# A change to a kernel

A Trainium2 kernel in Tile. Each change is traced through the code before it is run; then its result is given, and at the end why.

## The reference

~~~python
import numpy as np
import jax
import jax.numpy as jnp
def _softmax(x, axis=-1):
    return jax.nn.softmax(x, axis=axis)
def _gelu(x):
    return jax.nn.gelu(x, approximate=True)
def _silu(x):
    return jax.nn.silu(x)
def _sigmoid(x):
    return jax.nn.sigmoid(x)
def _layernorm(x, axis=-1, eps=1e-5):
    m = jnp.mean(x, axis=axis, keepdims=True)
    v = jnp.var(x, axis=axis, keepdims=True)
    return (x - m) / jnp.sqrt(v + eps)
def _scatter_add(tgt, idx, src, axis=0):
    return tgt.at[idx].add(src)
def _segment_sum(src, seg, n):
    return jax.ops.segment_sum(src, seg, n)
kernel_name = 'mk_adj_preln_d2_adj_256_2c36fb'
def setup_inputs(seed: int = 0):
    np.random.seed(seed)
    _w = jnp.asarray
    def _rec_inputs():
        import jax
        import jax.numpy as jnp
        _gk = jax.random.key(seed)
        x = -0.0005207 + 1.001 * jax.random.normal(jax.random.fold_in(_gk, 1), (16, 1024, 256), jnp.float32)
        _a = jax.random.bernoulli(jax.random.fold_in(_gk, 2), 0.015625, (16, 1024, 1024))
        _a = jnp.logical_or(_a, jnp.swapaxes(_a, -1, -2))
        _a = jnp.logical_or(_a, jnp.eye(1024, dtype=bool))
        adj = _a.astype(jnp.int32)
        return x, adj
    x, adj = _rec_inputs()
    def _L0_gnn_setup():
        import jax, jax.numpy as jnp
        import numpy as np
        B, N, D, H = (4, 2048, 256, 8)
        HD = D // H
        DFF = 4 * D
        EPS = 1e-05
        def layer_norm(x, gamma, beta):
            mu = jnp.mean(x, axis=-1, keepdims=True)
            var = jnp.mean(jnp.square(x - mu), axis=-1, keepdims=True)
            return (x - mu) * jax.lax.rsqrt(var + EPS) * gamma + beta
        key = jax.random.key(seed)
        ks = jax.random.split(key, 10)
        x = jax.random.normal(ks[0], (B, N, D), dtype=jnp.float32)
        adj = jax.random.randint(ks[1], (B, N, N), 0, 2).astype(jnp.int32)
        idx = jnp.arange(N)
        adj = adj.at[:, idx, idx].set(1)
        gamma1 = 1.0 + 0.02 * jax.random.normal(ks[2], (D,), dtype=jnp.float32)
        beta1 = 0.02 * jax.random.normal(ks[3], (D,), dtype=jnp.float32)
        gamma2 = 1.0 + 0.02 * jax.random.normal(ks[4], (D,), dtype=jnp.float32)
        beta2 = 0.02 * jax.random.normal(ks[5], (D,), dtype=jnp.float32)
        W1 = 0.02 * jax.random.normal(ks[6], (D, DFF), dtype=jnp.float32)
        b1 = 0.01 * jax.random.normal(ks[7], (DFF,), dtype=jnp.float32)
        W2 = 0.02 * jax.random.normal(ks[8], (DFF, D), dtype=jnp.float32)
        b2 = 0.01 * jax.random.normal(ks[9], (D,), dtype=jnp.float32)
        return {'x': x, 'adj_matrix': adj, 'gamma1': gamma1, 'beta1': beta1, 'gamma2': gamma2, 'beta2': beta2, 'W1': W1, 'b1': b1, 'W2': W2, 'b2': b2}
    _L0_gnn_all = _L0_gnn_setup()
    _L0_gnn_in = {k: v for k, v in _L0_gnn_all.items() if k in ('gamma1', 'beta1', 'gamma2', 'beta2', 'W1', 'b1', 'W2', 'b2', )}
    del _L0_gnn_all
    def _L1_gnn_setup():
        import jax, jax.numpy as jnp
        import numpy as np
        B, N, F_IN, F_OUT = (1, 8192, 256, 256)
        ALPHA = 0.2
        NEG_INF = -9000000000000000.0
        key = jax.random.key(seed)
        ks = jax.random.split(key, 8)
        feat = jax.random.normal(ks[0], (B, N, F_IN), dtype=jnp.float32)
        adj = jax.random.randint(ks[1], (B, N, N), 0, 2, dtype=jnp.int32)
        s = 1.414 * (6.0 / (F_IN + F_OUT)) ** 0.5
        W = jax.random.uniform(ks[2], (F_IN, F_OUT), minval=-s, maxval=s, dtype=jnp.float32)
        a_1 = jax.random.normal(ks[3], (F_OUT, 1), dtype=jnp.float32) * 0.1
        a_2 = jax.random.normal(ks[4], (F_OUT, 1), dtype=jnp.float32) * 0.1
        a_12 = jax.random.normal(ks[5], (F_OUT, F_OUT), dtype=jnp.float32) * (1.0 / F_OUT ** 0.5)
        W_1 = jax.random.uniform(ks[6], (F_IN, F_OUT), minval=-s, maxval=s, dtype=jnp.float32)
        W_2 = jax.random.uniform(ks[7], (F_IN, F_OUT), minval=-s, maxval=s, dtype=jnp.float32)
        return {'feat': feat, 'adj': adj, 'W': W, 'a_1': a_1, 'a_2': a_2, 'a_12': a_12, 'W_1': W_1, 'W_2': W_2}
    _L1_gnn_all = _L1_gnn_setup()
    _L1_gnn_in = {k: v for k, v in _L1_gnn_all.items() if k in ('W', 'a_1', 'a_2', 'a_12', 'W_1', 'W_2', )}
    del _L1_gnn_all
    return {
        "x": x,
        "adj": adj,
        "L0_gnn_gamma1": _L0_gnn_in["gamma1"],
        "L0_gnn_beta1": _L0_gnn_in["beta1"],
        "L0_gnn_gamma2": _L0_gnn_in["gamma2"],
        "L0_gnn_beta2": _L0_gnn_in["beta2"],
        "L0_gnn_W1": _L0_gnn_in["W1"],
        "L0_gnn_b1": _L0_gnn_in["b1"],
        "L0_gnn_W2": _L0_gnn_in["W2"],
        "L0_gnn_b2": _L0_gnn_in["b2"],
        "L1_gnn_W": _L1_gnn_in["W"],
        "L1_gnn_a_1": _L1_gnn_in["a_1"],
        "L1_gnn_a_2": _L1_gnn_in["a_2"],
        "L1_gnn_a_12": _L1_gnn_in["a_12"],
        "L1_gnn_W_1": _L1_gnn_in["W_1"],
        "L1_gnn_W_2": _L1_gnn_in["W_2"],
    }
def reference(x, adj, L0_gnn_gamma1, L0_gnn_beta1, L0_gnn_gamma2, L0_gnn_beta2, L0_gnn_W1, L0_gnn_b1, L0_gnn_W2, L0_gnn_b2, L1_gnn_W, L1_gnn_a_1, L1_gnn_a_2, L1_gnn_a_12, L1_gnn_W_1, L1_gnn_W_2):
    import jax
    import jax.numpy as jnp
    def _L0_gnn_ref(x, adj_matrix, gamma1, beta1, gamma2, beta2, W1, b1, W2, b2):
        import jax, jax.numpy as jnp
        import numpy as np
        B, N, D, H = (4, 2048, 256, 8)
        HD = D // H
        DFF = 4 * D
        EPS = 1e-05
        def layer_norm(x, gamma, beta):
            mu = jnp.mean(x, axis=-1, keepdims=True)
            var = jnp.mean(jnp.square(x - mu), axis=-1, keepdims=True)
            return (x - mu) * jax.lax.rsqrt(var + EPS) * gamma + beta
        b_, n_, d_ = x.shape
        normed = layer_norm(x, gamma1, beta1)
        qkv = normed.reshape(b_, n_, H, HD).transpose(0, 2, 1, 3)
        scale = 1.0 / jnp.sqrt(jnp.asarray(HD, dtype=x.dtype))
        scores = jnp.einsum('bhqd,bhkd->bhqk', qkv, qkv) * scale
        mask = adj_matrix[:, None, :, :] > 0
        masked = jnp.where(mask, scores, -jnp.inf)
        attn = jax.nn.softmax(masked, axis=-1)
        out = jnp.einsum('bhqk,bhkd->bhqd', attn, qkv)
        out = out.transpose(0, 2, 1, 3).reshape(b_, n_, d_)
        x = x + out
        y = layer_norm(x, gamma2, beta2)
        mlp = jax.nn.gelu(y @ W1 + b1, approximate=False) @ W2 + b2
        return x + mlp
    def _L1_gnn_ref(feat, adj, W, a_1, a_2, a_12, W_1, W_2):
        import jax, jax.numpy as jnp
        import numpy as np
        B, N, F_IN, F_OUT = (1, 8192, 256, 256)
        ALPHA = 0.2
        NEG_INF = -9000000000000000.0
        h = jnp.matmul(feat, W)
        Ax = jnp.matmul(h, a_1)
        Ay = jnp.matmul(h, a_2)
        A_xy = jnp.matmul(jnp.matmul(h, a_12), jnp.swapaxes(h, 1, 2))
        logits = jnp.swapaxes(Ax, 1, 2) + Ay + A_xy
        e = jax.nn.leaky_relu(logits, negative_slope=ALPHA)
        e = jnp.where(adj > 0, e, NEG_INF)
        attention = jax.nn.softmax(e, axis=-1)
        h_prime = jnp.matmul(attention, feat)
        h_out = jnp.matmul(feat, W_1) + jnp.matmul(h_prime, W_2)
        return jax.nn.elu(h_out)
    h = jnp.maximum(_layernorm(x, axis=-1), 0.0)
    x = x + _L0_gnn_ref(h, adj, L0_gnn_gamma1, L0_gnn_beta1, L0_gnn_gamma2, L0_gnn_beta2, L0_gnn_W1, L0_gnn_b1, L0_gnn_W2, L0_gnn_b2)
    h = jnp.maximum(_layernorm(x, axis=-1), 0.0)
    x = x + _L1_gnn_ref(h, adj, L1_gnn_W, L1_gnn_a_1, L1_gnn_a_2, L1_gnn_a_12, L1_gnn_W_1, L1_gnn_W_2)
    return x
~~~

## The kernel

This version passes the check below. Parts that the changes do not touch are left out, as marked.

~~~python
import math
from contextlib import ExitStack
import concourse.bass as bass
import concourse.tile as tile
from concourse import mybir
from concourse.masks import make_identity
from concourse._compat import with_exitstack
F32 = mybir.dt.float32
BF16 = mybir.dt.bfloat16
I32 = mybir.dt.int32
AF = mybir.ActivationFunctionType
ALU = mybir.AluOpType
P = 128
EPS = 1e-5
NEG = -(2.0**53)
ALPHA = 0.2
@with_exitstack
def general_path(
    ctx: ExitStack,
    tc: tile.TileContext,
    x: bass.AP,
    adj: bass.AP,
# ... lines 23 to 37 left out
):
    nc = tc.nc
    B, N, D = x.shape
    DFF = W1.shape[1]
    H, HD = 8, D // 8
    SLOT = 64
    NT = N // P
    NPAIR = H // 2
    DC = D // P
    FC = DFF // P
    QW = 512
    NQH = N // QW
    TPH = QW // P
    SCALE = 1.0 / math.sqrt(HD)
    const = ctx.enter_context(tc.tile_pool(name="const", bufs=1))
    xp = ctx.enter_context(tc.tile_pool(name="xp", bufs=2))
    adjp = ctx.enter_context(tc.tile_pool(name="adjp", bufs=2))
    mqp = ctx.enter_context(tc.tile_pool(name="mqp", bufs=NT + 2))
    mkp = ctx.enter_context(tc.tile_pool(name="mkp", bufs=NT))
    bigp = ctx.enter_context(tc.tile_pool(name="bigp", bufs=3))
    midp = ctx.enter_context(tc.tile_pool(name="midp", bufs=5))
    rowp = ctx.enter_context(tc.tile_pool(name="rowp", bufs=5))
    tmpp = ctx.enter_context(tc.tile_pool(name="tmpp", bufs=2))
    smallp = ctx.enter_context(tc.tile_pool(name="smallp", bufs=3))
    psc = ctx.enter_context(tc.tile_pool(name="psc", bufs=3, space=bass.MemoryType.PSUM))
    psm = ctx.enter_context(tc.tile_pool(name="psm", bufs=2, space=bass.MemoryType.PSUM))
    def sc_tile(name):
        return psc.tile([P, 2, QW], F32, tag="sc", name=name)
    def ps_tile(shape, name, dtype=F32):
        return psm.tile(shape, dtype, tag="ps", name=name)
    def load_x():
        xt = xp.tile([P, NT, D], F32, tag="x", name=f"x_{b}")
        nc.sync.dma_start(xt, x[bass.ds(bi, 1)].rearrange("o (t p) d -> p (o t) d", p=P))
        return xt
    def load_mask(t):
        a = adjp.tile([P, N], I32, tag="adj", name=f"adj_{b}_{t}")
        nc.sync.dma_start(a, adj[bass.ds(bi, 1), t * P : (t + 1) * P, :].rearrange("o p k -> p (o k)"))
        m = mqp.tile([P, N], BF16, tag="mq", name=f"mq_{b}_{t}")
        nc.vector.tensor_scalar(m, a, 0.0, NEG, op0=ALU.is_le, op1=ALU.mult)
        return m
    ident = const.tile([P, P], F32, name="ident")
    make_identity(nc, ident)
    identb = const.tile([P, P], BF16, name="identb")
    nc.vector.tensor_copy(identb, ident)
    mhalf = const.tile([P, NT], F32, name="mhalf")
    nc.gpsimd.memset(mhalf, -0.5)
    def broadcast_row(src, name):
        t = const.tile([P, D], F32, name=name)
        nc.scalar.dma_start(t, bass.AP(tensor=src.tensor, offset=src.offset, ap=[[0, P], [1, D]]))
        return t
    def columns(src, n, name):
        t = const.tile([P, n], F32, name=name)
        nc.scalar.dma_start(t, bass.AP(tensor=src.tensor, offset=src.offset, ap=[[1, P], [P, n]]))
        return t
    def weight(src, name):
        k, n = src.shape
        t = const.tile([P, k // P, n], F32, name=name)
        nc.scalar.dma_start(t, src.rearrange("(c p) n -> p c n", p=P))
        return t
# ... lines 97 to 105 left out
    w2 = weight(W2, "w2")
# ... lines 107 to 110 left out
    def norm_stats(src, nt, name):
        st = smallp.tile([P, nt, nc.vector.BN_STATS_DIM], F32, tag="st", name=f"st_{name}")
        mv = smallp.tile([P, nt, nc.vector.BN_AGGR_DIM], F32, tag="mv", name=f"mv_{name}")
        for t in range(nt):
            nc.vector.bn_stats(st[:, t, :], src[:, t, :])
            nc.vector.bn_aggr(mv[:, t, :], st[:, t, :])
        ve = smallp.tile([P, nt], F32, tag="ve", name=f"ve_{name}")
        nc.vector.tensor_scalar_add(ve, mv[:, :, 1], EPS)
        rs = smallp.tile([P, nt], F32, tag="rs", name=f"rs_{name}")
        nc.gpsimd.tensor_tensor(rs, ve, mhalf[:, :nt], op=ALU.pow)
        return mv, rs
    def normalize(dst, src, mv, rs, t):
        nc.vector.tensor_scalar(
            dst, src, mv[:, t, 0:1], rs[:, t : t + 1], op0=ALU.subtract, op1=ALU.mult
        )
    b = 0
    with tc.For_i(0, B, 1) as bi:
# ... lines 128 to 130 left out
        h = midp.tile([P, NT, D], F32, tag="mid", name=f"h_{b}")
# ... lines 132 to 134 left out
        va = bigp.tile([P, NT, H, SLOT], F32, tag="big", name=f"va_{b}")
# ... lines 136 to 138 left out
        kT = bigp.tile([P, NPAIR, N], F32, tag="big", name=f"kT_{b}")
        for t in range(NT):
            nrm = tmpp.tile([P, D], F32, tag="w1", bufs=4, name=f"nrm_{b}_{t}")
# ... lines 142 to 154 left out
        qT = bigp.tile([P, NPAIR, N], F32, tag="big", name=f"qT_{b}")
        for t in range(NT):
            mx = smallp.tile([P, H], F32, tag="mx", name=f"mx_{b}_{t}")
# ... lines 158 to 181 left out
            bad = smallp.tile([P, H], F32, tag="bad", name=f"bad_{b}_{t}")
            nc.vector.tensor_scalar(bad, mx, 1.0e23, 0.0, op0=ALU.mult, op1=ALU.mult)
            qa = tmpp.tile([P, H, SLOT], F32, tag="w2", name=f"qa_{b}_{t}")
# ... lines 185 to 193 left out
        for kt in range(NT):
# ... lines 195 to 197 left out
            m = mkp.tile([P, N], BF16, tag="mk", name=f"mk_{b}_{kt}")
            nc.scalar.copy(m, pt.rearrange("p t q -> p (t q)"))
            mk.append(m)
        def scores(pr, qh, kt):
            sc = sc_tile(f"s2_{b}_{pr}_{qh}_{kt}")
            qs = slice(qh * QW, (qh + 1) * QW)
            for j in range(2):
                nc.tensor.matmul(sc[:, j, :], identb, mk[kt][:, qs], start=True, stop=False)
            for j in range(2):
                r = j * SLOT
                nc.tensor.matmul(
                    sc[:, j, :],
                    kT[r : r + HD + 1, pr, kt * P : (kt + 1) * P],
                    qT[r : r + HD + 1, pr, qs],
                    start=False,
                    stop=True,
                )
            e = rowp.tile([P, 2, QW], F32, tag="row", name=f"e_{b}_{pr}_{qh}_{kt}")
            nc.scalar.activation(e, sc, AF.Exp, scale=SCALE)
            return e
        o_ps = {}
        def weigh(pr, qh, kt, e):
            if kt == 0:
                o_ps[pr, qh] = ps_tile([P, QW], f"o_{b}_{pr}_{qh}")
            o = o_ps[pr, qh]
            for j in range(2):
                nc.tensor.matmul(
                    o[j * SLOT : (j + 1) * SLOT, :],
                    va[:, kt, 2 * pr + j, :],
                    e[:, j, :],
                    start=(kt == 0),
                    stop=(kt == NT - 1),
                )
            if kt < NT - 1:
                return
            os = tmpp.tile([P, QW], F32, tag="w2", name=f"os_{b}_{pr}_{qh}")
            nc.vector.tensor_copy(os, o)
            pt = ps_tile([P, TPH, 2, SLOT], f"pto_{b}_{pr}_{qh}")
            for t in range(TPH):
                nc.tensor.transpose(
                    pt[:, t].rearrange("p j s -> p (j s)"), os[:, t * P : (t + 1) * P], ident
                )
            rl = smallp.tile([P, TPH, 2], F32, tag="rl", name=f"rl_{b}_{pr}_{qh}")
            nc.vector.reciprocal(rl, pt[:, :, :, HD])
            ot = tmpp.tile([P, TPH, 2, HD], F32, tag="w1", bufs=4, name=f"ot_{b}_{pr}_{qh}")
            nc.vector.tensor_mul(
                ot, pt[:, :, :, :HD], rl.unsqueeze(3).to_broadcast([P, TPH, 2, HD])
            )
            hs = h[:, qh * TPH : (qh + 1) * TPH, pr * 2 * HD : (pr + 1) * 2 * HD]
            nc.gpsimd.tensor_add(hs, hs, ot.rearrange("p t j d -> p t (j d)"))
        units = [(pr, qh, kt) for pr in range(NPAIR) for qh in range(NQH) for kt in range(NT)]
        before = None
# ... lines 250 to 256 left out
        for qh in range(NQH):
            y = rowp.tile([P, TPH, D], F32, tag="row", name=f"y_{b}_{qh}")
            yT = midp.tile([P, DC, QW], F32, tag="mid", name=f"yT_{b}_{qh}")
            for t in range(TPH):
                normalize(y[:, t, :], h[:, qh * TPH + t, :], mv, rs, qh * TPH + t)
            for dc in range(DC):
                pt = ps_tile([P, TPH, P], f"pty_{b}_{qh}_{dc}")
                for t in range(TPH):
                    nc.tensor.transpose(pt[:, t, :], y[:, t, dc * P : (dc + 1) * P], ident)
# ... lines 266 to 273 left out
            for t in range(qh * TPH, (qh + 1) * TPH):
                nc.gpsimd.tensor_add(h[:, t, :], h[:, t, :], b2r)
                nc.gpsimd.tensor_add(xt[:, t, :], xt[:, t, :], h[:, t, :])
            hid = bigp.tile([P, FC, QW], F32, tag="big", name=f"hid_{b}_{qh}")
            for f0 in range(0, FC, 2):
# ... lines 279 to 291 left out
            for t in range(TPH):
                po = ps_tile([P, D], f"po_{b}_{qh}_{t}")
                for f in range(FC):
                    nc.tensor.matmul(
                        po,
                        hid[:, f, t * P : (t + 1) * P],
                        w2[:, f, :],
                        start=(f == 0),
                        stop=(f == FC - 1),
# ... lines 301 to 304 left out
        fT = midp.tile([P, DC, N], F32, tag="mid", name=f"fT_{b}")
        for qh in range(NQH):
            ft = rowp.tile([P, TPH, D], F32, tag="row", name=f"ft_{b}_{qh}")
            for t in range(TPH):
                normalize(ft[:, t, :], xt[:, qh * TPH + t, :], mv, rs, qh * TPH + t)
            for dc in range(DC):
                pt = ps_tile([P, TPH, P], f"ptf_{b}_{qh}_{dc}")
                for t in range(TPH):
                    nc.tensor.transpose(pt[:, t, :], ft[:, t, dc * P : (dc + 1) * P], ident)
# ... lines 314 to 316 left out
        hT = midp.tile([P, DC, N], F32, tag="mid", name=f"hT_{b}")
        tT = midp.tile([P, DC, N], F32, tag="mid", name=f"tT_{b}")
        def project(dst, wt, src, name, bias=None):
            for oc in range(DC):
                pp = sc_tile(f"{name}_{b}_{oc}")
                for dc in range(DC):
                    for qh in range(NQH):
                        nc.tensor.matmul(
                            pp[:, qh, :],
                            wt[:, dc, oc * P : (oc + 1) * P],
                            src[:, dc, qh * QW : (qh + 1) * QW],
                            start=(dc == 0),
                            stop=(dc == DC - 1),
                        )
                pf = pp.rearrange("p c q -> p (c q)")
                if bias is None:
                    nc.scalar.copy(dst[:, oc, :], pf)
                else:
                    nc.vector.tensor_scalar_add(dst[:, oc, :], pf, bias[:, oc : oc + 1])
        project(hT, wl, fT, "phT")
        project(tT, wa, hT, "ptT", a1c)
        pay = ps_tile([P, NT], f"pay_{b}")
        for t in range(NT):
            for dc in range(DC):
# ... lines 341 to 347 left out
        ay = smallp.tile([P, NT], F32, tag="ay", name=f"ay_{b}")
        nc.vector.tensor_copy(ay, pay)
        gw = midp.tile([P, NT, D], F32, tag="mid", name=f"gw_{b}")
        for t0 in range(0, NT, 2):
            pg = ps_tile([P, 2, D], f"pg_{b}_{t0}")
            for t in range(t0, t0 + 2):
                for dc in range(DC):
# ... lines 355 to 362 left out
        def logits(t):
# ... lines 364 to 373 left out
            e = rowp.tile([P, N], F32, tag="row", name=f"e1_{b}_{t}")
# ... lines 375 to 377 left out
            m1 = smallp.tile([P, 3], F32, tag="m1", name=f"m1_{b}_{t}")
# ... lines 379 to 386 left out
            l1 = smallp.tile([P, 2], F32, tag="l1", name=f"l1_{b}_{t}")
            nc.scalar.activation(e, e, AF.Exp, bias=m1[:, 2:3], accum_out=l1[:, 0:1])
            nc.vector.reciprocal(l1[:, 1:2], l1[:, 0:1])
            return e, l1
        def attend(t, e, l1):
            pt = sc_tile(f"ptp_{b}_{t}").rearrange("p c (k q) -> p (c k) q", q=P)
            for kt in range(NT):
                nc.tensor.transpose(pt[:, kt, :], e[:, kt * P : (kt + 1) * P], ident)
            pT = rowp.tile([P, NT, P], F32, tag="row", name=f"pT_{b}_{t}")
            nc.scalar.copy(pT[:, : NT // 2], pt[:, : NT // 2])
            nc.vector.tensor_copy(pT[:, NT // 2 :], pt[:, NT // 2 :])
            pf = ps_tile([P, D], f"pf_{b}_{t}")
            for dc in range(DC):
                nc.tensor.matmul(
# ... lines 401 to 406 left out
            z = tmpp.tile([P, D], F32, tag="w1", bufs=4, name=f"z_{b}_{t}")
            nc.scalar.copy(z, pf)
            pa = ps_tile([P, D], f"pa_{b}_{t}")
            for kt in range(NT):
                nc.tensor.matmul(
# ... lines 412 to 414 left out
            en = tmpp.tile([P, D], F32, tag="w1", bufs=4, name=f"en_{b}_{t}")
# ... lines 416 to 418 left out
            nc.vector.scalar_tensor_tensor(z, z, 0.0, en, op0=ALU.max, op1=ALU.add)
            nc.gpsimd.tensor_add(z, z, xt[:, t, :])
            nc.sync.dma_start(out[bass.ds(bi, 1), t * P : (t + 1) * P, :].rearrange("o p d -> p (o d)"), z)
        before = None
        for t in range(NT):
# ... lines 424 to 449 left out
):
    nc = tc.nc
    B, N, D = x.shape
    DFF = W1.shape[1]
    H, HD = 8, D // 8
    GH = 4
    NG = H // GH
    NT = N // P
    DC = D // P
    FC = DFF // P
    QW = 512
    NQH = N // QW
    TPH = QW // P
    CW = 256
    NCH = N // CW
    TPC = CW // P
    SCALE = 1.0 / math.sqrt(HD)
    pool = lambda name, bufs, **kw: ctx.enter_context(tc.tile_pool(name=name, bufs=bufs, **kw))
    const = pool("const", 1)
    xap = pool("xap", 2)
    xbp = pool("xbp", NT + 2)
    adjp = pool("adjp", 2)
    mqp = pool("mqp", 2)
    mkp = pool("mkp", 2)
    hp = pool("hp", 2)
    vp = pool("vp", 2)
    midp = pool("midp", 3)
    ep = pool("ep", 4)
    lp1 = pool("lp1", 2)
    tmpp = pool("tmpp", 2)
    smallp = pool("smallp", 3)
    psc = pool("psc", 1, space=bass.MemoryType.PSUM)
    pso = pool("pso", 1, space=bass.MemoryType.PSUM)
    psm = pool("psm", 2, space=bass.MemoryType.PSUM)
    def ps_tile(shape, name, dtype=F32):
        return psm.tile(shape, dtype, tag="ps", name=name)
    def load_mask(b, t, tag, bufs):
        m = mqp.tile([P, N], BF16, tag=tag, bufs=bufs, name=f"{tag}_{b}_{t}")
        for c in range(0, N, QW):
            a = adjp.tile([P, QW], I32, tag="adj", name=f"adj_{tag}_{b}_{t}_{c}")
            nc.sync.dma_start(a, adj[b, t * P : (t + 1) * P, c : c + QW])
            nc.vector.tensor_scalar(m[:, c : c + QW], a, 0.0, NEG, op0=ALU.is_le, op1=ALU.mult)
        return m
    ident = const.tile([P, P], F32, name="ident")
    make_identity(nc, ident)
    identb = const.tile([P, P], BF16, name="identb")
    nc.vector.tensor_copy(identb, ident)
    ones = const.tile([P, HD], F32, name="ones")
    nc.gpsimd.memset(ones, 1.0)
    mhalf = const.tile([P, NT], F32, name="mhalf")
    nc.gpsimd.memset(mhalf, -0.5)
    def broadcast_row(src, name):
        t = const.tile([P, D], F32, name=name)
        nc.scalar.dma_start(t, bass.AP(tensor=src.tensor, offset=src.offset, ap=[[0, P], [1, D]]))
        return t
    def columns(src, n, name):
        t = const.tile([P, n], F32, name=name)
        nc.scalar.dma_start(t, bass.AP(tensor=src.tensor, offset=src.offset, ap=[[1, P], [P, n]]))
        return t
    def weight(src, name, pad=0):
        k, n = src.shape
        t = const.tile([P, k // P, n + pad], F32, name=name)
        nc.scalar.dma_start(t[:, :, :n], src.rearrange("(c p) n -> p c n", p=P))
        return t
    g1 = broadcast_row(gamma1, "g1")
    be1 = broadcast_row(beta1, "be1")
# ... lines 516 to 521 left out
    w1 = weight(W1, "w1")
    w2 = weight(W2, "w2")
    wo1 = weight(W_1, "wo1")
    wo2 = weight(W_2, "wo2", pad=2)
    wm = const.tile([P, DC, D], F32, name="wm")
    w_a1 = const.tile([P, DC], F32, name="w_a1")
    def staged(src, name):
        t = ep.tile([P, DC, D], F32, tag="e", name=name)
        nc.scalar.dma_start(t, src.rearrange("(c p) n -> p c n", p=P))
        return t
    def transposed(src, name):
        dst = ep.tile([P, DC, D], F32, tag="e", name=name)
        for oc in range(DC):
            pt = ps_tile([P, DC, P], f"p_{name}_{oc}")
            for ic in range(DC):
                nc.tensor.transpose(pt[:, ic, :], src[:, ic, oc * P : (oc + 1) * P], ident)
            nc.vector.tensor_copy(dst[:, oc, :], pt.rearrange("p c q -> p (c q)"))
        return dst
    def product(dst, lhs, rhs, n, name):
        for oc in range(DC):
            pp = ps_tile([P, n], f"p_{name}_{oc}")
            for kc in range(DC):
                nc.tensor.matmul(
                    pp,
                    lhs[:, kc, oc * P : (oc + 1) * P],
                    rhs[:, kc, :n],
                    start=(kc == 0),
                    stop=(kc == DC - 1),
                )
            nc.vector.tensor_copy(dst[:, oc, :], pp)
    wT = transposed(staged(W, "wl"), "wT")
    waT = transposed(staged(a_12, "wa"), "waT")
    wb = ep.tile([P, DC, D], F32, tag="e", name="wb")
# ... lines 555 to 557 left out
    product(wo2[:, :, D : D + 1], wT, a2c.unsqueeze(2), 1, "w_a2")
    nc.gpsimd.memset(wo2[:, :, D + 1 : D + 2], 0.0)
    def norm_stats(srcs, name):
        nt = len(srcs)
        st = smallp.tile([P, nt, nc.vector.BN_STATS_DIM], F32, tag="st", name=f"st_{name}")
        mv = smallp.tile([P, nt, nc.vector.BN_AGGR_DIM], F32, tag="mv", name=f"mv_{name}")
        for t in range(nt):
            nc.vector.bn_stats(st[:, t, :], srcs[t])
            nc.vector.bn_aggr(mv[:, t, :], st[:, t, :])
        ve = smallp.tile([P, nt], F32, tag="ve", name=f"ve_{name}")
        nc.vector.tensor_scalar_add(ve, mv[:, :, 1], EPS)
        rs = smallp.tile([P, nt], F32, tag="rs", name=f"rs_{name}")
        nc.gpsimd.tensor_tensor(rs, ve, mhalf[:, :nt], op=ALU.pow)
        return mv, rs
    def normalize(dst, src, mv, rs, t):
        nc.vector.tensor_scalar(
            dst, src, mv[:, t, 0:1], rs[:, t : t + 1], op0=ALU.subtract, op1=ALU.mult
        )
    hs = {}
    def prologue(b, st):
        h = hs[b] = hp.tile([P, NT, D], F32, tag="h", name=f"h_{b}")
        for t0 in range(0, NT, TPC):
            xa = xap.tile([P, TPC, D], F32, tag="xa", name=f"xa_{b}_{t0}")
# ... lines 581 to 589 left out
        va = st["va"] = vp.tile([P, NT, D], F32, tag="va", name=f"va_{b}")
        kT = st["kT"] = vp.tile([P, NG, N], F32, tag="kT", name=f"kT_{b}")
        for t0 in range(0, NT, TPC):
            mv, rs = norm_stats([h[:, t0 + i, :] for i in range(TPC)], f"b{b}_{t0}")
            for i in range(TPC):
                t = t0 + i
                nrm = tmpp.tile([P, D], F32, tag="w1", bufs=4, name=f"nrm_{b}_{t}")
                normalize(nrm, h[:, t, :], mv, rs, i)
                nc.gpsimd.tensor_mul(nrm, nrm, g1)
                nc.gpsimd.tensor_add(va[:, t, :], nrm, be1)
            yield
            for i in range(TPC):
                t = t0 + i
                pt = ps_tile([P, NG, P], f"ptk_{b}_{t}")
                for g in range(NG):
                    nc.tensor.transpose(pt[:, g, :], va[:, t, g * P : (g + 1) * P], ident)
                nc.scalar.copy(kT[:, :, t * P : (t + 1) * P], pt)
            yield
    def turn_masks(b, qh, st):
        m = st[qh] = mkp.tile([P, NT, QW], BF16, tag="mk", name=f"mk_{b}_{qh}")
        ahead = load_mask(b, qh * TPH, "mqa", 2)
        for t in range(TPH):
            mq, ahead = ahead, None
            if t + 1 < TPH:
                ahead = load_mask(b, qh * TPH + t + 1, "mqa", 2)
            yield
            pt = ps_tile([P, NT, P], f"ptm_{b}_{qh}_{t}", BF16)
            for kt in range(NT):
                nc.tensor.transpose(pt[:, kt, :], mq[:, kt * P : (kt + 1) * P], identb)
            nc.scalar.copy(m[:, :, t * P : (t + 1) * P], pt)
    scored, summed = [], []
    def finish(b, qh, g, cs):
        h = hs[b]
        pts = []
        for n, c in cs:
            pt = ps_tile([P, TPH, P], f"pt{n}_{b}_{g}_{qh}")
            for t in range(TPH):
                nc.tensor.transpose(pt[:, t, :], c[:, t * P : (t + 1) * P], ident)
            pts.append(pt.rearrange("p t (j d) -> p t j d", d=HD))
        rl = smallp.tile([P, TPH, GH], F32, tag="rl", name=f"rl_{b}_{g}_{qh}")
        nc.vector.reciprocal(rl, pts[0][:, :, :, 0])
        ot = tmpp.tile([P, TPH, GH, HD], F32, tag="w2", bufs=3, name=f"ot_{b}_{g}_{qh}")
        nc.vector.tensor_mul(ot, pts[1], rl.unsqueeze(3).to_broadcast([P, TPH, GH, HD]))
        ho = h[:, qh * TPH : (qh + 1) * TPH, g * P : (g + 1) * P]
        nc.gpsimd.tensor_add(ho, ho, ot.rearrange("p t j d -> p t (j d)"))
    def attention(b, st):
        va, kT = st["va"], st["kT"]
        def scores(qh, g, kt):
            qs = slice(qh * QW, (qh + 1) * QW)
            sc = psc.tile([P, GH, QW], F32, tag="sc", name=f"s_{b}_{g}_{qh}_{kt}")
            for j in range(GH):
                r = slice(j * HD, (j + 1) * HD)
                nc.tensor.matmul(
                    sc[:, j, :],
                    kT[r, g, kt * P : (kt + 1) * P],
                    kT[r, g, qs],
                    start=True,
                    stop=True,
                )
            mb = st[qh][:, kt, :].unsqueeze(1).to_broadcast([P, 2, QW])
            es = []
            for i in range(2):
                e = ep.tile([P, 2, QW], F32, tag="e", name=f"e_{b}_{g}_{qh}_{kt}_{i}")
                nc.vector.tensor_tensor(e, sc[:, 2 * i : 2 * i + 2, :], mb, op=ALU.add)
                nc.scalar.activation(e, e, AF.Exp, scale=SCALE)
                es.append(e)
            return es
        acc = {}
        def weigh(qh, g, kt, es):
            if kt == 0:
                acc[g, qh] = [
                    pso.tile([P, QW], F32, tag=n, name=f"{n}_{b}_{g}_{qh}") for n in ("o", "den")
                ]
            o, den = acc[g, qh]
            for dst, lhs in (
                (o, [va[:, kt, (g * GH + j) * HD : (g * GH + j + 1) * HD] for j in range(GH)]),
                (den, [ones] * GH),
            ):
                for j in range(GH):
                    nc.tensor.matmul(
                        dst[j * HD : (j + 1) * HD, :],
                        lhs[j],
                        es[j // 2][:, j % 2, :],
                        start=(kt == 0),
                        stop=(kt == NT - 1),
                    )
            if kt < NT - 1:
                return
            cs = []
            for src, n in ((den, "ds"), (o, "os")):
                c = tmpp.tile([P, QW], F32, tag="w2", bufs=3, name=f"{n}_{b}_{g}_{qh}")
                (nc.vector.tensor_copy if n == "os" else nc.scalar.copy)(c, src)
                cs.append((n, c))
            summed.append((b, qh, g, cs))
        units = [(qh, g, kt) for qh in range(NQH) for g in range(NG) for kt in range(NT)]
        for u in units:
            es = scores(*u)
            while summed:
                finish(*summed.pop())
            while scored:
                f, args = scored.pop()
                f(*args)
            scored.append((weigh, (*u, es)))
            yield
    def close_attention():
        while scored:
            f, args = scored.pop()
            f(*args)
        yield
        while summed:
            finish(*summed.pop())
    def rest(b, tail):
        h = hs[b]
        xt = []
        for t in range(NT):
            xt.append(xbp.tile([P, D], F32, tag="xb", name=f"xb_{b}_{t}"))
            nc.sync.dma_start(xt[t], x[b, t * P : (t + 1) * P, :])
        def prepare(c):
            ts = range(c * TPC, (c + 1) * TPC)
            mv, rs = norm_stats([h[:, t, :] for t in ts], f"c{b}_{c}")
            y = tmpp.tile([P, TPC, D], F32, tag="y", name=f"y_{b}_{c}")
            for i, t in enumerate(ts):
                normalize(y[:, i, :], h[:, t, :], mv, rs, i)
                nc.gpsimd.tensor_add(h[:, t, :], h[:, t, :], b2r)
                nc.gpsimd.tensor_add(xt[t], xt[t], h[:, t, :])
            return y
        def turn(c, y):
            yT = tmpp.tile([P, DC, CW], F32, tag="yT", name=f"yT_{b}_{c}")
            pt = ps_tile([P, DC, CW], f"pty_{b}_{c}")
            for dc in range(DC):
                for i in range(TPC):
                    nc.tensor.transpose(
                        pt[:, dc, i * P : (i + 1) * P], y[:, i, dc * P : (dc + 1) * P], ident
                    )
            for dc in range(DC):
                nc.vector.tensor_scalar(
                    yT[:, dc, :],
                    pt[:, dc, :],
                    g2[:, dc : dc + 1],
                    be2[:, dc : dc + 1],
                    op0=ALU.mult,
                    op1=ALU.add,
                )
            return yT
        def expand(c, yT):
            hid = midp.tile([P, FC, CW], F32, tag="mid", name=f"hid_{b}_{c}")
            for f0 in range(0, FC, 2):
                ph = ps_tile([P, 2, CW], f"ph_{b}_{c}_{f0}")
                for i in range(2):
                    for dc in range(DC):
                        nc.tensor.matmul(
                            ph[:, i, :],
                            w1[:, dc, (f0 + i) * P : (f0 + i + 1) * P],
                            yT[:, dc, :],
                            start=(dc == 0),
                            stop=(dc == DC - 1),
                        )
                nc.vector.tensor_tensor(
                    hid[:, f0 : f0 + 2, :],
                    ph,
                    b1c[:, f0 : f0 + 2].unsqueeze(2).to_broadcast([P, 2, CW]),
                    op=ALU.add,
                )
                yield 1.75, True
            nc.scalar.activation(hid, hid, AF.Gelu)
            return hid
        def contract(c, hid):
            for i in range(TPC):
                t = c * TPC + i
                po = ps_tile([P, D], f"po_{b}_{t}")
                for f in range(FC):
                    nc.tensor.matmul(
                        po,
                        hid[:, f, i * P : (i + 1) * P],
                        w2[:, f, :],
                        start=(f == 0),
                        stop=(f == FC - 1),
                    )
                nc.vector.tensor_add(xt[t], po, xt[t])
                yield 3.5, True
        def prepare1(c):
            mv, rs = norm_stats(xt[c * TPC : (c + 1) * TPC], f"d{b}_{c}")
            ft = tmpp.tile([P, TPC, D], F32, tag="y", name=f"ft_{b}_{c}")
            for i in range(TPC):
                normalize(ft[:, i, :], xt[c * TPC + i], mv, rs, i)
            return ft
        def turn1(c, ft, fT):
            pt = ps_tile([P, DC, CW], f"ptf_{b}_{c}")
            for i in range(TPC):
                for dc in range(DC):
                    nc.tensor.transpose(
                        pt[:, dc, i * P : (i + 1) * P], ft[:, i, dc * P : (dc + 1) * P], ident
                    )
            nc.scalar.activation(fT[:, :, c * CW : (c + 1) * CW], pt, AF.Relu)
        def project(qh, fT, tT):
            for oc in range(DC):
                pp = ps_tile([P, QW], f"ptT_{b}_{oc}_{qh}")
                for dc in range(DC):
                    nc.tensor.matmul(
# ... lines 789 to 799 left out
                )
                yield 1.75, True
        def values(t, fT, gw):
            pg = ps_tile([P, D + 2], f"pg_{b}_{t}")
            for dc in range(DC):
                nc.tensor.matmul(
                    pg,
                    fT[:, dc, t * P : (t + 1) * P],
                    wo2[:, dc, :],
                    start=(dc == 0),
                    stop=(dc == DC - 1),
                )
            nc.scalar.copy(gw[:, t, :], pg)
            return 0.9, t % 2 == 1
        def logits(t, c, e):
            lg = ps_tile([P, QW], f"lg_{b}_{t}_{c}")
            for dc in range(DC):
                nc.tensor.matmul(
# ... lines 818 to 826 left out
        def soften(t, e, mq):
            m1 = smallp.tile([P, 3], F32, tag="m1", name=f"m1_{b}_{t}")
# ... lines 829 to 836 left out
            l1 = smallp.tile([P, 2], F32, tag="l1", name=f"l1_{b}_{t}")
            nc.scalar.activation(e, e, AF.Exp, bias=m1[:, 2:3], accum_out=l1[:, 0:1])
            nc.vector.reciprocal(l1[:, 1:2], l1[:, 0:1])
            return l1
        def turn_weights(t, e, half):
            pt = ps_tile([P, TPH, P], f"ptp_{b}_{t}_{half}")
            for i in range(TPH):
                k = half * TPH + i
                nc.tensor.transpose(pt[:, i, :], e[:, k * P : (k + 1) * P], ident)
            pT = lp1.tile([P, TPH, P], F32, tag="pT", bufs=3, name=f"pT_{b}_{t}_{half}")
            nc.scalar.copy(pT, pt)
            return pT
        def attend(t, pTs, l1):
            z = tmpp.tile([P, D], F32, tag="w1", bufs=4, name=f"z_{b}_{t}")
            pf = ps_tile([P, D], f"pf_{b}_{t}")
            for dc in range(DC):
                nc.tensor.matmul(
# ... lines 854 to 858 left out
                )
            nc.scalar.copy(z, pf)
            pa = ps_tile([P, D], f"pa_{b}_{t}")
            for kt in range(NT):
                nc.tensor.matmul(
# ... lines 864 to 870 left out
            en = tmpp.tile([P, D], F32, tag="w1", bufs=4, name=f"en_{b}_{t}")
            nc.vector.tensor_scalar_min(en, z, 0.0)
            nc.scalar.activation(en, en, AF.Exp)
            nc.vector.tensor_scalar_add(en, en, -1.0)
            nc.vector.scalar_tensor_tensor(z, z, 0.0, en, op0=ALU.max, op1=ALU.add)
            nc.gpsimd.tensor_add(z, z, xt[t])
            nc.sync.dma_start(out[b, t * P : (t + 1) * P, :], z)
        y = {0: prepare(0), 1: prepare(1)}
        yield 0.0, True
        yT = {0: turn(0, y[0])}
        yield 0.5, True
        hid = {0: (yield from expand(0, yT[0]))}
        y[2] = prepare(2)
        yT[1] = turn(1, y[1])
        yield 0.5, True
        yield from tail()
        hid[1] = yield from expand(1, yT[1])
        y[3] = prepare(3)
        yT[2] = turn(2, y[2])
        yield 0.5, True
        yield from contract(0, hid[0])
        hid[2] = yield from expand(2, yT[2])
        yT[3] = turn(3, y[3])
        yield 0.5, True
        yield from contract(1, hid[1])
        ft = {0: prepare1(0)}
        hid[3] = yield from expand(3, yT[3])
        ft[1] = prepare1(1)
        yield from contract(2, hid[2])
        fT = midp.tile([P, DC, N], F32, tag="mid", name=f"fT_{b}")
        turn1(0, ft[0], fT)
        yield 0.5, False
        turn1(1, ft[1], fT)
        yield 0.5, True
        ft[2] = prepare1(2)
        yield from contract(3, hid[3])
        tT = midp.tile([P, DC, N], F32, tag="mid", name=f"tT_{b}")
        gw = midp.tile([P, NT, D + 2], F32, tag="gw", bufs=1, name=f"gw_{b}")
        ft[3] = prepare1(3)
        yield from project(0, fT, tT)
        turn1(2, ft[2], fT)
        yield 0.5, True
        for t in range(NT // 2):
            yield values(t, fT, gw)
        turn1(3, ft[3], fT)
        yield 0.5, True
        for t in range(NT // 2, NT - 2):
            yield values(t, fT, gw)
        yield from project(1, fT, tT)
        for t in range(NT - 2, NT):
            yield values(t, fT, gw)
        mq = load_mask(b, 0, "mqb", 3)
        before = None
        for t in range(NT):
            ahead = load_mask(b, t + 1, "mqb", 3) if t + 1 < NT else None
            e = lp1.tile([P, N], F32, tag="e1", name=f"e1_{b}_{t}")
            for c in range(NQH):
# ... lines 928 to 930 left out
            if before is not None:
                pTs = [turn_weights(before[0], before[1], i) for i in range(2)]
                yield 0.9, True
                attend(before[0], pTs, before[2])
                yield 4.4, True
            else:
                yield 0.0, True
            before = (t, e, l1)
            mq = ahead
        def tail():
            pTs = [turn_weights(before[0], before[1], i) for i in range(2)]
            yield 0.9, True
            attend(before[0], pTs, before[2])
            yield 4.4, True
        return tail
    B_US = 151.0
    def spread(pieces, n, start, end):
        yield start
        for i, _ in enumerate(pieces):
            yield start + (end - start) * (i + 1) / n
    states = [{} for _ in range(B + 1)]
    def stream_a():
        for b in range(B):
            yield from spread(attention(b, states[b]), 32, b, b + 1)
        yield from spread(close_attention(), 2, B, B + 0.05)
    def stream_b():
        tail = lambda: iter(())
        for b in range(B):
            done = 0.0
            place = b + 0.95
            yield place
            pieces = rest(b, tail)
            while True:
                try:
                    us, others = next(pieces)
                except StopIteration as end:
                    tail = end.value
                    break
                done += us
                if others:
                    place = b + 1 + done / B_US
                yield place
        for _ in tail():
            yield B + 1
    def stream_c():
        for b in range(B):
            yield from spread(prologue(b, states[b]), 12, b - 0.6, b - 0.05)
    def stream_m():
        for b in range(B):
            for qh in range(NQH):
                yield from spread(turn_masks(b, qh, states[b]), 4, b + 0.5 * qh - 0.4, b + 0.5 * qh - 0.03)
    streams = [stream_a(), stream_b(), stream_c(), stream_m()]
    places = [next(s, None) for s in streams]
    while any(p is not None for p in places):
        i = min((p, i) for i, p in enumerate(places) if p is not None)[1]
        places[i] = next(streams[i], None)
    last = None
    for i in nc.cur_bb.bb.instructions:
        if i.engine == mybir.EngineType.PE:
            if last is not None:
                tc.add_manual_dep(
# ... lines 992 to 999 left out
BOUND = 72.0
def kernel_body(tc, x, adj, gamma1, beta1, *rest):
    nc = tc.nc
    D = x.shape[2]
    with tc.tile_pool(name="bound", bufs=1) as pool:
        r = pool.tile([1, 2, D], F32, name="bound_rows")
        for i, src in enumerate((gamma1, beta1)):
            nc.sync.dma_start(
                r[:, i, :], bass.AP(tensor=src.tensor, offset=src.offset, ap=[[0, 1], [1, D]])
            )
        m = pool.tile([1, 2], F32, name="bound_max")
        nc.vector.tensor_reduce(
            m, r, axis=mybir.AxisListType.X, op=ALU.max, apply_absolute_value=True
        )
        s = pool.tile([1, 1], F32, name="bound_sum")
        nc.vector.tensor_scalar_mul(s, m[:, 1:2], math.sqrt(32.0))
        nc.vector.scalar_tensor_tensor(s, m[:, 0:1], 16.0, s, op0=ALU.mult, op1=ALU.add)
        flag = pool.tile([1, 1], I32, name="bounded")
# ... lines 1018 to 1025 left out
_INS = [
# ... lines 1027 to 1030 left out
def kernel(**inputs):
    import numpy as _np
    import concourse.bacc as _bacc
    import concourse.tile as _tile
    from concourse import mybir as _mybir
    from concourse.bass_utils import run_bass_kernel_spmd as _run
    nc = _bacc.Bacc("TRN2", target_bir_lowering=False, num_devices=1)
    arrays, args = {}, []
    for name in _INS:
        a = _np.ascontiguousarray(inputs[name])
        arrays[f"in_{name}_dram"] = a
        args.append(nc.dram_tensor(f"in_{name}_dram", a.shape, _mybir.dt.from_np(a.dtype), kind="ExternalInput").ap())
    shape = inputs["x"].shape
    args.append(nc.dram_tensor("out_0_dram", shape, _mybir.dt.float32, kind="ExternalOutput").ap())
    with _tile.TileContext(nc) as tc:
        kernel_body(tc, *args)
    r = _run(nc, [arrays], core_ids=[0])
    return r.results[0]["out_0_dram"]
~~~

## The check

Each version is built for the chip and then run in the instruction-level simulator with its race detector on. The run must end, and the outputs must be finite and agree with the reference within bounds. A version can fail by a data race, a semaphore race, a deadlock, NaN or inf, wrong values, a read of memory that it has not written, or a refusal by the build. The simulator fills memory that was never written with NaN and refuses most reads of bytes that still belong to an earlier tile. Tile gives a tile its slot at its first write; tiles of one tag take their slots in the order in which the code first writes them, while other ready work may be reordered; a deadlock over slots is found when the kernel is built.

## Change 1, to the kernel above

~~~diff
--- before.py
+++ after.py
@@ -475,12 +475,13 @@
     vp = pool("vp", 2)
     midp = pool("midp", 3)
     ep = pool("ep", 4)
+    accp = pool("accp", 1)
     lp1 = pool("lp1", 2)
     tmpp = pool("tmpp", 2)
     smallp = pool("smallp", 3)
     psc = pool("psc", 1, space=bass.MemoryType.PSUM)
     pso = pool("pso", 1, space=bass.MemoryType.PSUM)
-    psm = pool("psm", 2, space=bass.MemoryType.PSUM)
+    psm = pool("psm", 3, space=bass.MemoryType.PSUM)
     def ps_tile(shape, name, dtype=F32):
         return psm.tile(shape, dtype, tag="ps", name=name)
     def load_mask(b, t, tag, bufs):
@@ -617,11 +618,20 @@
             for kt in range(NT):
                 nc.tensor.transpose(pt[:, kt, :], mq[:, kt * P : (kt + 1) * P], identb)
             nc.scalar.copy(m[:, :, t * P : (t + 1) * P], pt)
-    scored, summed = [], []
-    def finish(b, qh, g, cs):
+    scored, weighed, totalled = [], [], []
+    def total(b, qh, g, os, acc):
+        den = ps_tile([P, QW], f"den_{b}_{g}_{qh}")
+        for j in range(GH):
+            nc.tensor.matmul(
+                den[j * HD : (j + 1) * HD, :], ones, acc[j // 2][:, j % 2, :], start=True, stop=True
+            )
+        ds = tmpp.tile([P, QW], F32, tag="w2", bufs=3, name=f"ds_{b}_{g}_{qh}")
+        nc.scalar.copy(ds, den)
+        totalled.append((b, qh, g, ds, os))
+    def finish(b, qh, g, ds, os):
         h = hs[b]
         pts = []
-        for n, c in cs:
+        for n, c in (("ds", ds), ("os", os)):
             pt = ps_tile([P, TPH, P], f"pt{n}_{b}_{g}_{qh}")
             for t in range(TPH):
                 nc.tensor.transpose(pt[:, t, :], c[:, t * P : (t + 1) * P], ident)
@@ -657,47 +667,51 @@
         acc = {}
         def weigh(qh, g, kt, es):
             if kt == 0:
-                acc[g, qh] = [
-                    pso.tile([P, QW], F32, tag=n, name=f"{n}_{b}_{g}_{qh}") for n in ("o", "den")
+                acc[g, qh] = pso.tile([P, QW], F32, tag="o", name=f"o_{b}_{g}_{qh}")
+            o = acc[g, qh]
+            for j in range(GH):
+                nc.tensor.matmul(
+                    o[j * HD : (j + 1) * HD, :],
+                    va[:, kt, (g * GH + j) * HD : (g * GH + j + 1) * HD],
+                    es[j // 2][:, j % 2, :],
+                    start=(kt == 0),
+                    stop=(kt == NT - 1),
+                )
+            if kt == NT - 1:
+                c = tmpp.tile([P, QW], F32, tag="w2", bufs=3, name=f"os_{b}_{g}_{qh}")
+                nc.vector.tensor_copy(c, o)
+                weighed.append((b, qh, g, c, sums.pop((g, qh))))
+        sums, first = {}, {}
+        def add_up(qh, g, kt, es):
+            if kt == 0:
+                first[g, qh] = es
+                return
+            if kt == 1:
+                sums[g, qh] = [
+                    accp.tile([P, 2, QW], F32, tag=f"acc{i}", name=f"acc_{b}_{g}_{qh}_{i}")
+                    for i in range(2)
                 ]
-            o, den = acc[g, qh]
-            for dst, lhs in (
-                (o, [va[:, kt, (g * GH + j) * HD : (g * GH + j + 1) * HD] for j in range(GH)]),
-                (den, [ones] * GH),
-            ):
-                for j in range(GH):
-                    nc.tensor.matmul(
-                        dst[j * HD : (j + 1) * HD, :],
-                        lhs[j],
-                        es[j // 2][:, j % 2, :],
-                        start=(kt == 0),
-                        stop=(kt == NT - 1),
-                    )
-            if kt < NT - 1:
-                return
-            cs = []
-            for src, n in ((den, "ds"), (o, "os")):
-                c = tmpp.tile([P, QW], F32, tag="w2", bufs=3, name=f"{n}_{b}_{g}_{qh}")
-                (nc.vector.tensor_copy if n == "os" else nc.scalar.copy)(c, src)
-                cs.append((n, c))
-            summed.append((b, qh, g, cs))
+            for i, a in enumerate(sums[g, qh]):
+                nc.gpsimd.tensor_add(a, first[g, qh][i] if kt == 1 else a, es[i])
         units = [(qh, g, kt) for qh in range(NQH) for g in range(NG) for kt in range(NT)]
         for u in units:
             es = scores(*u)
-            while summed:
-                finish(*summed.pop())
-            while scored:
-                f, args = scored.pop()
-                f(*args)
+            go_on()
             scored.append((weigh, (*u, es)))
+            add_up(*u, es)
             yield
-    def close_attention():
-        while scored:
+    def go_on():
+        if totalled:
+            finish(*totalled.pop())
+        if weighed:
+            total(*weighed.pop())
+        if scored:
             f, args = scored.pop()
             f(*args)
-        yield
-        while summed:
-            finish(*summed.pop())
+    def close_attention():
+        for _ in range(3):
+            go_on()
+            yield
     def rest(b, tail):
         h = hs[b]
         xt = []
@@ -880,10 +894,10 @@
         yT = {0: turn(0, y[0])}
         yield 0.5, True
         hid = {0: (yield from expand(0, yT[0]))}
-        y[2] = prepare(2)
         yT[1] = turn(1, y[1])
         yield 0.5, True
         yield from tail()
+        y[2] = prepare(2)
         hid[1] = yield from expand(1, yT[1])
         y[3] = prepare(3)
         yT[2] = turn(2, y[2])
@@ -952,9 +966,9 @@
     def stream_a():
         for b in range(B):
             yield from spread(attention(b, states[b]), 32, b, b + 1)
-        yield from spread(close_attention(), 2, B, B + 0.05)
+        yield from spread(close_attention(), 3, B, B + 0.05)
     def stream_b():
-        tail = lambda: iter(())
+        tail = lambda: iter([(5.3, True)])
         for b in range(B):
             done = 0.0
             place = b + 0.95
~~~

### Trace

**Step 1. Hunks in order.**
1. A pool `accp` (bufs 1) is added, and `psm` goes from 2 to 3 buffers.
2. The lists become `scored, weighed, totalled`. A new `total` computes `den` in a `ps` tile and copies it to `ds` (tag `w2`). `finish` takes `ds, os`.
3. `weigh` keeps only `o`. `add_up` sums `es` on GpSimd into tags `acc0`/`acc1`. `go_on` runs finish, total, weigh. `close_attention` has three pieces.
4. `prepare(2)` moves behind `yield from tail()`.
5. The closing spread has n = 3, and the first `tail` yields `(5.3, True)`.

**Step 2. PSUM banks.** `psc` holds `[P, 4, 512]` F32, 8 KiB or 4 banks. `pso` now has only tag `o`, 1 bank, since the `den` tag is gone. `psm` has 3 banks. 4+1+3 = 8, exactly the eight banks the Trainium skill's PSUM page gives. This fits.

**Step 3. SBUF, in bytes per partition.** Each accumulator is 2·512·4 = 4096, so `accp` adds 8192.
- Constants: 512+256+128+32+1024+1024, `w1` 8192, `w2` 8192, `wo1` 2048, `wo2` 2064 (2080 padded), `wm` 2048, `w_a1` 32. Lines 516 to 521 are left out, but the names `b2r`, `g2`, `be2`, `b1c`, `a1c`, `a2c` suggest 1024 + 5·32. About 26752.
- xap 4096, xbp 10240, adjp 4096, mqp 4096+6144, mkp 16384, hp 16384, vp 32768, midp 24576+8256, ep 16384, lp1 8192+6144, tmpp 4096+6144+4096+4096: 176192.
- smallp: about 864.

The sum is 203808, with `accp` 212000. The SBUF page gives about 208 KiB usable, 212992. It fits by roughly 1 KB if the `bound` pool (a little over 2 KB) is closed by then. Lines 1018 to 1025 are left out, so its scope is not visible. This stays a risk, not a finding.

**Step 4. Does `total` read completed sums?** Take one group G, kt 0 to 7.
- kt=0: `first[g, qh] = es`.
- kt=1: `acc` tiles are written whole, `first + es`, so nothing unwritten is read.
- kt=2..7: `a + es[i]`, in place.

At trip 7 `add_up` runs before the yield. At trip 8 (kt=0 of the next group) `go_on` runs `weigh(kt=7)`, which does `sums.pop((g, qh))`; the key exists and all eight terms are in it. Trip 9 runs `total`, trip 10 runs `finish`. `sums` belongs to the closure of its own `attention(b)`, so a weigh carried into batch b+1 still pops the right entry.

**Step 5. Does the single `acc` slot deadlock?** The next group's first write to `acc0` is `add_up(kt=1)` at trip 9. In that trip `go_on()` precedes `add_up(*u, es)`, so `total`, the last reader, is already in the program. `total` needs a `ps` bank, `ones`, the old sums and a `w2` slot for `ds`. No cycle forms.

**Step 6. Tag `e`, four slots.** At kt=1, the tiles of kt=0 and kt=1 fill all four. The kt=0 pair is read last by `weigh(kt=0)` and `add_up(kt=1)`, both in trip kt=1. The scores of kt=2 come afterwards and wait on them. In a middle trip, kt=4, the pair taken over is that of kt=2, read by `add_up(kt=2)` and by `weigh(kt=2)` in trip 3. Both readers are earlier.

**Step 7. Tags `w2` and `ps`, and `o`.** First writes in `w2` run `os` (trip 8), `ds` (trip 9), `ot` (trip 10): three live tiles for three slots. The next `os` comes at trip 16, after `finish` has read the old one. `finish` holds two `ps` banks at once, out of three; `total` holds one, emptied by `nc.scalar.copy(ds, den)`. The next group's first write of `o` is at trip 9, and the copy out of `o` was issued at trip 8.

**Step 8. Is `den` right?** Four matmuls write `den[j * HD : (j + 1) * HD, :]`, partitions 0, 32, 64, 96, each with `start=True, stop=True`. The PSUM page puts the cleared region at the bank and the quadrants written, so the four do not disturb one another. The contraction over 128 partitions sums the keys of a tile, and `acc` has summed the eight tiles. `acc[j // 2][:, j % 2, :]` matches the head order of `es`. `finish` still sees `ds` first, so `pts[0]` is the denominator. The GpSimd adds touch only SBUF operands.

**Step 9. Does `rest` read `h` before the last `finish` adds to it?** Finish now comes one trip later: trip 2 of batch b+1, at place b+1+2/32 = b+1.0625.
- `prepare(0)` and `prepare(1)` run at b+0.95 and read tiles 0..3, qh=0, whose last finish is unit 18 of 32. Ordered.
- `prepare(2)` reads tiles 4 and 5. Its old position follows expand(0): 0.5+4·1.75 = 7.5, place 7.5/151 = 0.0497, which is before 0.0625. There it would have read an unfinished `h`.
- At its new position, turn(1) gives 8.0, then the tail adds 0.9+4.4, total 13.3, place 0.0881. That is after 0.0625.
- For b=0 no earlier batch exists, and `iter([(5.3, True)])` supplies the same 5.3, so 0.0881 again.
- For the last batch, the third `go_on` runs at B+0.0333. Ordered.

**Step 10. Moved `prepare(2)` and neighbours.** `y_2` takes the slot of `y_0`, last read by turn(0). `hid[1]` does not use it, and turn(2) comes later. The tail uses `z`, `en` and the old batch's `xt[7]`; ten `xb` slots hold eight new ones and that one. `h` of batch b+2 is first written from b+1.4, long after the later finish. `close_attention` drains weigh, total and finish in three calls, so nothing stays queued.

**Step 11. Forecast.** Dataflow, slots and trace order close. The riskiest new access is `prepare(2)` reading `h` against the delayed `finish`; the move behind `yield from tail()` together with the `(5.3, True)` stand-in closes it. The remaining doubt is SBUF space, about 1 KB under the limit by the printed tiles, with the scope of `bound` unseen. A pass is forecast, with a build refusal for space as the next likely result.

Verdict before the run: it passes the check (chance of passing: 77 in 100).

### Result

The version passed the check. It also gave the right result on a Trainium2 chip.

## Why change 1 passed

A near version gave wrong values:

~~~text
output 0 (16, 1024, 256): relative error 4.453e-02 (under 2e-2 is asked for); farthest at (0, 636, 213): 5.820425987243652 for 12.557461738586426
~~~

From that version to this one:

~~~diff
--- before.py
+++ after.py
@@ -969,5 +969,5 @@
         yield from spread(close_attention(), 3, B, B + 0.05)
     def stream_b():
-        tail = lambda: iter(())
+        tail = lambda: iter([(5.3, True)])
         for b in range(B):
             done = 0.0
~~~

The change delays the last `finish` of a batch by one trip: `weigh` now runs in trip 0 of the next batch, `total` in trip 1 and `finish` in trip 2, at place b+1+2/32 = b+1.0625. `prepare(2)` reads `h` tiles 4 and 5, which that `finish` still updates. Its old place, 7.5/151, is b+1.0497, too early. Behind `yield from tail()` it comes at 13.3/151, b+1.0881.

Batch 0 has no earlier batch whose tail could supply 0.9+4.4. The near version's `tail = lambda: iter(())` adds nothing, so `prepare(2)` runs there at 8.0/151, place 1.0530, before `finish` at 1.0625. `iter([(5.3, True)])` restores 1.0881.

The message fits: the farthest element (0, 636, 213) is in batch 0, tile 4 (rows 512 to 639), columns 128 to 255, the g=1 half that the last `finish` adds to. The deciding rule comes from the code: the places fix program order. The near run's error was finite wrong values, as expected when `prepare(2)` is simply traced before the add.

The trace in hindsight. The forecast was right. Step 9 decided it: it put `finish` at b+1.0625 and `prepare(2)` at b+1.0881, and treated batch 0 separately through `iter([(5.3, True)])`. Recounted: 0.5+4·1.75 = 7.5, plus 0.5 is 8.0, plus 5.3 is 13.3; the third closing piece runs at B+0.0333. Step 3 rested on left-out lines and guessed constant tiles (26752+176192+864+8192 = 212000 of about 208 KiB); the passing build settles its open doubt that SBUF might not hold `accp`. The chip's right result also bears out the order of step 9.

To carry over. When a change adds a pipeline stage before an in-place update in code interleaved by computed places, recount the place of every later reader, including the first batch, where a stand-in generator may not advance the count.
